# A change to a kernel

A Trainium2 kernel in raw Bass. Each change is traced through the code before it is run; then its result is given, and at the end why.

## The inputs

From the reference program:

~~~python
kernel_name = 'mk_adaln_d1_jaxref_r4_58890e'
_drawn_inputs = setup_inputs
def setup_inputs(seed: int=0):
    np.random.seed(seed)
    _w = jnp.asarray
    def _L0_attn_setup():
        import jax, jax.numpy as jnp
        import numpy as np
        B, T, EMB, HEADS = (4, 512, 256, 16)
        CHUNK = EMB // HEADS
        key = jax.random.key(seed)
        kx, kq, kk, kv, ku = jax.random.split(key, 5)
        s = CHUNK ** (-0.5)
        return {'x': jax.random.normal(kx, (B, T, EMB), jnp.float32), 'Wq': jax.random.normal(kq, (CHUNK, CHUNK), jnp.float32) * s, 'Wk': jax.random.normal(kk, (CHUNK, CHUNK), jnp.float32) * s, 'Wv': jax.random.normal(kv, (CHUNK, CHUNK), jnp.float32) * s, 'Wu': jax.random.normal(ku, (EMB, EMB), jnp.float32) * EMB ** (-0.5), 'bu': jnp.zeros((EMB,), jnp.float32)}
    _L0_attn_in = _L0_attn_setup()
    def _L0_ffn_setup():
        import jax, jax.numpy as jnp
        import numpy as np
        E = 16
        K = 4
        NG = 4
        TG = 2
        SCALE = 2.5
        NORM_TOPK = True
        H = 256
        I = 128
        SH_I = I * 2
        B, S = (2, 512)
        key = jax.random.key(seed)
        ks = jax.random.split(key, 9)
        def w(k, shape, fan_in):
            return jax.random.normal(k, shape, jnp.float32) * (1.0 / np.sqrt(fan_in))
        return {'hidden_states': jax.random.normal(ks[0], (B, S, H), jnp.float32), 'gate_w': w(ks[1], (E, H), H), 'gate_bias': jnp.zeros((E,), jnp.float32), 'Wg': w(ks[2], (E, I, H), H), 'Wu': w(ks[3], (E, I, H), H), 'Wd': w(ks[4], (E, H, I), I), 'Ws_g': w(ks[5], (SH_I, H), H), 'Ws_u': w(ks[6], (SH_I, H), H), 'Ws_d': w(ks[7], (H, SH_I), SH_I)}
    _L0_ffn_in = _L0_ffn_setup()
    _L0_c = _w((lambda *s: np.random.randn(*s).astype(np.float32) * 0.05)(1, 256))
    _L0_wmod = _w((lambda *s: np.random.randn(*s).astype(np.float32) * 0.05)(256, 6 * 256) * 256 ** (-0.5))
    _d = {'L0_attn_x': _L0_attn_in['x'], 'L0_attn_Wq': _L0_attn_in['Wq'], 'L0_attn_Wk': _L0_attn_in['Wk'], 'L0_attn_Wv': _L0_attn_in['Wv'], 'L0_attn_Wu': _L0_attn_in['Wu'], 'L0_attn_bu': _L0_attn_in['bu'], 'L0_ffn_gate_w': _L0_ffn_in['gate_w'], 'L0_ffn_gate_bias': _L0_ffn_in['gate_bias'], 'L0_ffn_Wg': _L0_ffn_in['Wg'], 'L0_ffn_Wu': _L0_ffn_in['Wu'], 'L0_ffn_Wd': _L0_ffn_in['Wd'], 'L0_ffn_Ws_g': _L0_ffn_in['Ws_g'], 'L0_ffn_Ws_u': _L0_ffn_in['Ws_u'], 'L0_ffn_Ws_d': _L0_ffn_in['Ws_d'], 'L0_c': _L0_c, 'L0_wmod': _L0_wmod}
    _x0 = _d['L0_attn_x']
    _d['L0_attn_x'] = jax.random.normal(jax.random.fold_in(jax.random.key(seed), 1), (1, 4096, 256), dtype=_x0.dtype)
    del _x0
    return _d
def setup_inputs(seed=0):
    import zlib
    import numpy as np
    out = dict(_drawn_inputs(seed))
    spreads = {'L0_attn_bu': (0.0, 0.1), 'L0_ffn_gate_bias': (0.0, 0.1)}
    factors = {}
    for name, (base, spread) in spreads.items():
        noise = np.random.default_rng([zlib.crc32(name.encode()), seed]).standard_normal(out[name].shape)
        drawn = base * np.exp(spread * noise) if base else spread * noise
        out[name] = jnp.asarray(drawn.astype(out[name].dtype))
    for name, factor in factors.items():
        out[name] = (out[name] * factor).astype(out[name].dtype)
    return out
~~~

## The kernel

This version passes the check below. Parts that the changes do not touch are left out, as marked.

~~~python
import itertools
from contextlib import ExitStack
import concourse.bass as bass
from concourse import mybir
F32 = mybir.dt.float32
F32R = mybir.dt.float32r
BF16 = mybir.dt.bfloat16
I32 = mybir.dt.int32
ALU = mybir.AluOpType
ACT = mybir.ActivationFunctionType
AX_X = mybir.AxisListType.X
P = 128
T = 4096
D = 256
H = 16
C = D // H
NS = D // P
NT = T // P
BW = 512
NB = T // BW
TPB = BW // P
# ... lines 22 to 25 left out
HG = H // NG4
RG = P // 2
ROWS = 3 * C
SROWS = ROWS + 1
VC = C + 1
E = 16
TOPK = 4
NG = 4
TG = 2
RSCALE = 2.5
I = 128
U = E + 2
WU = 2 * NS * I + D
EPG = E // NG
# ... lines 40 to 53 stand in the diff
        sp.wait_ge(t["s_recips"], 16 * n)
    sp.dma_start(t["lc"][:, :], d["sums"][0, n].rearrange("a (q m) -> (a q) m", m=HG * BW // P)).then_inc(t["s_lc"], 16)
def reciprocals(dve, t, n):
    dve.wait_ge(t["s_lc"], 16 * (n + 1))
    dve.reciprocal(t["lc"][:, :], t["lc"][:, :]).then_inc(t["s_recip"], 1)
def reciprocals_out(sp, t, d, n):
    sp.wait_ge(t["s_recip"], n + 1)
    sp.dma_start(d["sums"][1, n].rearrange("a (q m) -> (a q) m", m=HG * BW // P), t["lc"][:, :]).then_inc(t["s_recips"], 16)
def reciprocals_in(sp, t, d, n):
    sp.wait_ge(t["s_recips"], 16 * (n + 1))
    if n:
        sp.wait_ge(t["s_ym"], n)
    for a in range(HG):
        sp.dma_start(t["lb"][32 * a:32 * (a + 1), :], d["sums"][1, n, a:a + 1, :].broadcast_to([32, BW])
# ... lines 68 to 81 stand in the diff
    if b:
        eng.wait_ge(t["s_xg"], 16 * b)
    eng.dma_start(x_of(t, b), d["x"].rearrange("a (n p) c -> p (a n) c", p=P)[:, n:n + TPB, :]).then_inc(t["s_xg"], 16)
def x_of(t, b):
    return t["x"][:, TPB * (b % XR):TPB * (b % XR) + TPB, :]
def biased(pool, t, b):
    pool.wait_ge(t["s_xg"], 16 * (b + 1))
    pool.tensor_tensor(x_of(t, b), x_of(t, b), t["gab"][:, D:2 * D].unsqueeze(1).broadcast_to([P, TPB, D]),
                       ALU.add).then_inc(t["s_xb"], 1)
# ... lines 91 to 94 left out
def load_k_part(eng, t, d, G, ab, part, c0, c1, which):
    rows = d["ks"][part % 2, HG * C * G:HG * C * (G + 1), c0:c1]
    r0 = RG * ab + C * part
    eng.dma_start(t["K"][G % 2][r0:r0 + C, :, c0:c1].bitcast(F32),
                  rows.rearrange("(p g c) n -> g c p n", g=2, c=C)[ab]).then_inc(which, 16)
def load_q(eng, t, d, n):
    G, j = BLOCKS[n]
    for ab in range(2):
        for part in range(3):
            rows = d["qs"][part // 2, HG * C * G:HG * C * (G + 1), j * BW:(j + 1) * BW]
            r0 = RG * ab + C * part
            eng.dma_start(t["Q"][r0:r0 + C, n % QR, :, :].bitcast(F32),
                          rows.rearrange("(p g c) n -> g c p n", g=2, c=C)[ab]).then_inc(t["s_q"][n % QR], 16)
def stored(eng, t, c):
    eng.wait_ge(t["s_store"][c % 4], 16 * (c // 4 + 1))
def prepare(nc, t, d):
    with ExitStack() as ctx:
        def sb(name, shape, dt):
            return ctx.enter_context(nc.sbuf_tensor(name, shape, dt))
        def sem(name):
            return ctx.enter_context(nc.semaphore(name))
# ... lines 116 to 122 left out
        wrep = sb("wrep", [P, 3, C], F32)
        onb = t["od"][:, 0, 0:P].rearrange("p (h o) -> p h o", o=C)
        swap = t["gab"][:, 0:2 * P].rearrange("p (s n) -> p s n", n=P)
# ... lines 126 to 131 stand in the diff
        ve = sb("ve", [P, NT], F32)
        rstd = sb("rstd", [P, NT], F32)
        half = sb("half", [P, NT], F32)
        grow = t["od"][0:1, 0, :]
        burow = t["od"][0:1, 1, NT * 6:NT * 6 + D]
        gbt, gtmp = x[:, 0:3, :], x[0:1, TPB:TPB + 3, :]
        scolb = t["beyond"][:, 0:NS * P].rearrange("p (s n) -> p s n", n=P)
        t["ones"] = t["lb"][0:1, :]
# ... lines 140 to 144 left out
        modr = ctx.enter_context(nc.psum_tensor("modr", [P, BW], F32))
        s_c, s_wm, s_wr, s_bu = sem("c_in"), sem("wmod_in"), sem("wrep_in"), sem("bu_in")
        s_wm2 = sem("wmod_rest_in")
        s_x = [sem(f"x_in{g}") for g in range(4)]
        s_store = t["s_store"]
        s_pool, s_const, s_dve = sem("pool_chain"), sem("constants"), sem("dve_chain")
        s_silu, s_modp, s_mod = sem("silu_c"), sem("mod_psum"), sem("mod_ready")
        s_grow, s_bc, s_ve, s_rstd, s_xn = sem("ga_row"), sem("ga_bcast"), sem("ve"), sem("rstd"), sem("xn")
        s_ones, s_wide = sem("ones_row"), sem("silu_c_wide")
        s_tp, s_hT, s_wbd = sem("transposed"), sem("hT_ready"), sem("wbd_ready")
        s_qk, s_hi, s_lo = sem("qk_psum"), sem("high_part"), sem("low_part")
        s_vp, s_vc, s_v1 = sem("v_psum"), sem("v_copied"), sem("v_ones")
        GT = NT // 4
        chunks = [(b, 0, w) for b in range(NB) for w in range(2)] + [(0, 1, w) for w in range(2)]
        with nc.Block() as block:
            @block.sync
            def _(sp):
# ... lines 162 to 175 left out
                for c, (b, s, w) in enumerate(chunks):
# ... lines 177 to 180 left out
                    if c == 5:
                        stored(sp, t, 0)
# ... lines 183 to 188 stand in the diff
                def link(ins):
                    n[0] += 1
                    ins.then_inc(s_pool, 1)
                    pool.wait_ge(s_pool, n[0])
                def select(out, op, fill, base, pattern, channels):
                    link(pool.affine_select(out=out, in_=out, compare_op=op, fill=fill, base=base,
# ... lines 195 to 203 left out
                def power(g):
                    pool.wait_ge(s_ve, g + 1)
                    c0, c1 = g * GT, (g + 1) * GT
                    pool.tensor_tensor(rstd[:, c0:c1], ve[:, c0:c1], half[:, c0:c1], ALU.pow).then_inc(s_rstd, 1)
                    pool.wait_ge(s_rstd, g + 1)
# ... lines 209 to 226 left out
            def _(dve):
# ... lines 228 to 235 left out
                for w in range(3):
                    ins = dve.scalar_tensor_tensor(
                        out=wbd[:, w, :].rearrange("p (h o) -> p h o", o=C), in0=onb[:, :, :],
                        scalar=scale if w < 2 else 1.0, in1=wrep[:, w, :].unsqueeze(1).broadcast_to([P, P // C, C]),
                        op0=ALU.mult, op1=ALU.mult)
                ins.then_inc(s_wbd, 1)
                def modulation():
                    dve.wait_ge(s_modp, 1)
                    link(dve.tensor_copy(t["mod"][:, 0:4], modp[:, 0:4]))
# ... lines 245 to 252 stand in the diff
                    yield from floor_gate(gtmp[:, 0, :], gtmp)
                    yield dve.tensor_copy(grow[:, 0:D], gtmp[:, 0, :])
                    dve.wait_ge(s_bu, 16)
                    dve.tensor_tensor(grow[:, D:2 * D], gtmp[:, 0, :], burow[:, :], ALU.mult).then_inc(s_mod, 1)
                def floor_gate(src, b):
                    yield dve.tensor_scalar(b[:, 1, :], src, -1.0, None, ALU.mult)
                    yield dve.tensor_tensor(b[:, 1, :], b[:, 1, :], src, ALU.max)
                    yield dve.tensor_scalar(b[:, 2, :], src, 0.0, 2.0, ALU.is_ge, ALU.mult)
# ... lines 261 to 263 left out
                def statistics(g):
# ... lines 265 to 272 left out
                    dve.tensor_scalar(ve[:, ts[0]:ts[-1] + 1], mv[:, ts[0]:ts[-1] + 1, 1], EPS, None,
                                      ALU.add).then_inc(s_ve, 1)
                def normalised(b):
# ... lines 276 to 278 left out
                    for i in range(TPB * b, TPB * (b + 1)):
                        dve.tensor_scalar(xn[:, b % 2, i % TPB, :], x[:, i, :], mv[:, i, 0:1], rstd[:, i:i + 1],
                                          ALU.subtract, ALU.mult).then_inc(s_xn, 1)
# ... lines 282 to 307 left out
            def _(act):
# ... lines 309 to 315 left out
                act.wait_ge(s_mod, 1)
# ... lines 317 to 330 left out
                for c, (b, s, w) in enumerate(chunks):
# ... lines 332 to 336 left out
                    act.activation(hl[:, c % PR, 0, :], qk[c % QKR][:, :], ACT.Copy).then_inc(s_hi, 1)
# ... lines 338 to 340 left out
            def _(pe):
# ... lines 342 to 369 left out
                def gate_columns():
                    pe.wait_ge(s_wm2, 16)
                    pe.wait_ge(s_mod, 1)
# ... lines 373 to 398 left out
                pe.wait_ge(s_mod, 2)
# ... lines 400 to 415 left out
BLOCKS = [(G, j) for G in range(NG4) for j in (range(NB) if G % 2 == 0 else range(NB - 1, -1, -1))]
STEPS = [(G, j, k) for G, j in BLOCKS for k in key_order(j)]
FIRST = [i for i, step in enumerate(STEPS) if i == 0 or STEPS[i - 1][:2] != step[:2]]
LAST = [i - 1 for i in FIRST[1:]] + [len(STEPS) - 1]
NUMBER = {gj: n for n, gj in enumerate(BLOCKS)}
# ... lines 421 to 424 left out
    c0 = query_start(*STEPS[s][1:])
    return [(max(c0, h), h + BW // 2) for h in (0, BW // 2) if c0 < h + BW // 2]
# ... lines 427 to 433 stand in the diff
def clock(now):
    s = min(int(now), len(STEPS) - 1)
    return BEGINS[s] + (now - s) * (BEGINS[s + 1] - BEGINS[s])
def attention_order():
    jobs = []
    for n, (G, j) in enumerate(BLOCKS):
# ... lines 440 to 450 left out
    events, turned, chain = [], [], []
    ring, sent, asked, weighed = [0], [0], [0], [0]
    def fill(times):
        i = sum({"ST": 2, "X": 1}.get(kind, 0) for kind, e in events)
        events.append(("FILL", (i, times)))
# ... lines 456 to 459 left out
    def scores(now, most=len(jobs)):
        until = sent[0] + most
        while sent[0] < min(until, len(jobs)) and target(now) >= sent[0] + 1 - 1e-6:
            x, first, last = jobs[sent[0]]
# ... lines 464 to 473 left out
    def closing(now):
        before = len(events)
# ... lines 476 to 480 left out
        while chain and chain[0][0] <= clock(now):
            events.append(chain.pop(0)[1])
        return 1 if one else len(jobs)
    def weigh(now, upto_piece):
        while weighed[0] < upto_piece:
            s, h = pieces[weighed[0]]
            events.append(("PV", (s, h)))
            weighed[0] += 1
# ... lines 489 to 495 stand in the diff
    cut_at = cut_at[:3 * U]
# ... lines 497 to 501 left out
    for s, (G, j, k) in enumerate(STEPS):
        if s == K1_AT[0]:
            events.append(("K1", None))
# ... lines 505 to 511 stand in the diff
            events.append(("K", (0, K0_AT.index(s), None)))
        if s == WU_AT:
# ... lines 514 to 532 left out
        for u, at in enumerate(cut_at, NX):
            if s == at - 3:
                events.append(("WL", u))
            if s == at:
# ... lines 537 to 547 stand in the diff
        weigh(s, PIECES_BEFORE[s - 1] + 1 if s >= 1 else 0)
        scores(s + 1, closing(s + 1))
    weigh(len(STEPS), len(pieces))
    closing(len(STEPS) + 99)
    assert sent[0] == len(jobs) and not turned and not chain
    return events
def attend(nc, t, d):
    with ExitStack() as ctx:
        def sb(name, shape, dt):
            return ctx.enter_context(nc.sbuf_tensor(name, shape, dt))
        def sem(name):
            return ctx.enter_context(nc.semaphore("at_" + name))
# ... lines 560 to 566 left out
        od = t["od"]
# ... lines 568 to 570 left out
        S = [ctx.enter_context(nc.psum_tensor(f"S{i}", [P, 2, BW], F32)) for i in range(S_RING)]
        ST = [ctx.enter_context(nc.psum_tensor(f"ST{i}", [P, BW], F32)) for i in range(ST_BANKS)]
        O = ctx.enter_context(nc.psum_tensor("O", [P, BW], F32))
        s_piece = t["s_piece"]
        s_k = [None] + [sem(f"k{G}_in") for G in range(1, NG4)]
        s_q = t["s_q"]
        s_m = [sem(f"m_in{i}") for i in range(2)]
        s_ones, s_zero = t["s_ones"], sem("o_zero")
        s_full, s_free, s_nm = sem("s_full"), sem("s_free"), sem("nm_full")
        s_st, s_exp, s_pv, s_od = sem("st_full"), sem("exp_done"), sem("pv_done"), sem("od_done")
        s_tri = sem("triangle_cleared")
        s_pad, s_pads = sem("pad_made"), sem("pads_out")
        s_wl, s_wp, s_ws = sem("w_in"), sem("w_parts"), sem("w_out")
# ... lines 584 to 586 left out
        for kind, e in events:
# ... lines 588 to 594 left out
            def need(name, which, value):
                if value > reached.get(name, 0):
                    reached[name] = value
                    eng.wait_ge(which, value)
# ... lines 599 to 601 left out
        with nc.Block() as block:
            @block.sync
            def _(sp):
# ... lines 605 to 611 left out
                for kind, e in events:
                    if kind == "K1":
                        need("ones", s_ones[0], 16 * 2)
                        for g in range(2):
                            row = RG * g + ROWS
# ... lines 617 to 623 left out
                    elif kind == "L3":
                        reciprocals_out(sp, t, d, e)
                    elif kind == "L4":
                        reciprocals_in(sp, t, d, e)
                    elif kind == "L5":
                        heads_placed(sp, t, e, *BLOCKS[e])
                    elif kind == "LW":
# ... lines 631 to 636 stand in the diff
                        G, i, _ = e
                        if G > 1:
                            need("st", s_st, turns_upto(LAST[NB * (G - 1) - 1]))
                            need("ws", s_ws, 32 * NX)
                        if G:
                            load_k_part(sp, t, d, G, i // 3, i % 3, 0, T, s_k[G])
# ... lines 643 to 650 left out
                    elif kind == "M":
                        need("free", s_free, ring_of[("MT", e)] + 1)
                        for ab in range(2):
                            row = RG * ab + ROWS
# ... lines 655 to 679 left out
            def _(pool):
                need = needs(pool)
                for kind, e in events:
# ... lines 683 to 686 left out
                    elif kind == "PAD":
                        need("wl", s_wl, 16 * NX)
                        pool.memset(pad[:, 0:D + E], 0.0).then_inc(s_pad, 1)
                        pool.iota(pad[:, D + E:D + E + TPB * NG], [[P, TPB], [0, NG]], base=2 * T,
                                  channel_multiplier=1, allow_small_or_imprecise_dtypes=True).then_inc(s_pad, 1)
                    elif kind == "WP":
# ... lines 693 to 695 left out
                        if gated:
                            pool.tensor_tensor(wraw[:, :], wraw[:, :], t["gbB"][:, :], ALU.mult).then_inc(s_wp, 1)
# ... lines 698 to 701 left out
                    elif kind == "ST" and e[1] == 1:
                        s = e[0]
                        G, j, k = STEPS[s]
                        if k >= TPB * j:
# ... lines 706 to 708 left out
                            pool.affine_select(out=tri, in_=tri, compare_op=ALU.is_ge, fill=0.0, base=0,
                                               pattern=[[0, HG], [1, P]], channel_multiplier=-1).then_inc(s_tri, 1)
            @block.tensor
            def _(pe):
# ... lines 713 to 720 left out
                for kind, e in events:
                    if kind == "S":
                        slot, (n, p, r, c, w), first = e
                        G, j = BLOCKS[n]
# ... lines 725 to 745 left out
                    elif kind == "ST":
                        s, p = e
                        G, j, k = STEPS[s]
# ... lines 749 to 771 left out
                    elif kind == "PV":
                        s, h = e
                        G, j, k = STEPS[s]
# ... lines 775 to 795 left out
            def _(act):
                need = needs(act)
                for kind, e in events:
                    if kind == "ST":
                        s, p = e
                        G, j, k = STEPS[s]
# ... lines 802 to 809 left out
                    elif kind == "X":
                        i = turn_of["X", e]
                        need("st", s_st, i + 1)
                        need("wp", s_wp, 3 * e)
# ... lines 814 to 822 stand in the diff
                dve.memset(O[:, :], 0.0).then_inc(s_zero, 1)
                for kind, e in events:
                    if kind == "S":
                        slot, (n, p, r, c, w), first = e
                        need("full", s_full, slot + 1)
                        if first and n >= 2:
# ... lines 829 to 850 left out
                            dve.tensor_tensor(t["wu"][:, s, :], t["wu"][:, s, :], t["gab"][:, 0:D], ALU.mult
                                              ).then_inc(t["s_wus"], 1)
def project(nc, t, d, whole):
    with ExitStack() as ctx:
        def sb(name, shape, dt):
            return ctx.enter_context(nc.sbuf_tensor(name, shape, dt))
        def sem(name):
            return whole.enter_context(nc.semaphore(name))
        wu, gwT = t["wu"], t["gwT"]
# ... lines 860 to 866 left out
        r = t["routing"]
        pj = [ctx.enter_context(nc.psum_tensor(f"pj{i}", [P, BW], F32)) for i in range(2)]
        tpx = [ctx.enter_context(nc.psum_tensor(f"tpx{i}", [P, BW], F32)) for i in range(2)]
        gl = [ctx.enter_context(nc.psum_tensor(f"gl{i}", [P, BW], F32)) for i in range(2)]
        s_wu, s_wus, s_gw, s_bias = t["s_wu"], t["s_wus"], t["s_gw"], sem("bias_in")
        s_x1 = [sem("x1_out_first"), sem("x1_out_rest")]
        s_dve, s_half = sem("dve_chain2"), sem("half_ready")
        s_pj, s_x1r = sem("pj"), sem("x1_ready")
        s_ve, s_rstd, s_xn, s_tpx, s_h2 = sem("ve_ready"), sem("rstd_ready"), sem("xn_ready"), sem("tpx"), sem("h2_ready")
        s_route, s_pool = sem("router_chain"), sem("pool_chain2")
        s_gl, s_sig, s_mask, s_place = sem("gl"), sem("sigmoid"), sem("chosen"), sem("place")
        s_rows = sem("rows_ready")
        t["s_sig"], t["s_x1"], t["s_rows"] = s_sig, s_x1, s_rows
        s_xb, s_yT = t["s_xb"], t["s_yT"]
        s_const, s_xm, s_mul = sem("route_constants"), sem("x_normed"), sem("x_scaled")
        xe = t["xe"]
# ... lines 883 to 901 stand in the diff
                        sp.wait_ge(s_xm, TPB * (b - XR + 1))
                        load_x(sp, t, d, b)
        def scalar(act):
            act.dma_start(r["bias"], d["gbias"].unsqueeze(0).broadcast_to([P, E])).then_inc(s_bias, 16)
            def sigmoid(g):
                act.wait_ge(s_gl, g + 1)
                act.activation(r["scores"][g], gl[g][:, 0:QT * E].rearrange("p (a n) -> p a n", n=E),
                               ACT.Sigmoid).then_inc(s_sig, 1)
            def normalised(b):
                act.wait_ge(s_rstd, b + 1)
                act.wait_ge(s_pj, 2 * min(b + 2, NB))
                for i in range(TPB):
                    act.activation(xe[:, TPB * b + i, 0:D], x_of(t, b)[:, i, :], ACT.Identity,
                                   scale=rstd[:, b % 2, i:i + 1], bias=down[:, b % 2, i:i + 1]).then_inc(s_xm, 1)
            def normed(b):
                for s in range(NS):
                    act.wait_ge(s_tpx, NS * b + s + 1)
                    act.activation(h2[:, b % 2, s, :], tpx[s][:, :], ACT.Copy).then_inc(s_h2, 1)
                act.wait_ge(s_x1r, 2 * (b + 1))
                act.dma_start(d["x1"][b], x_of(t, b).rearrange("p a n -> p (a n)")).then_inc(s_x1[min(b, 1)], 16)
            for k in range(steps_in):
                if 0 <= k - 1 < NB:
                    normalised(k - 1)
                if 0 <= k - 2 < NB:
                    normed(k - 2)
                if k in (6, 10):
                    sigmoid((k - 6) // 4)
            act.wait_ge(s_bias, 16)
            act.wait_ge(s_x1[0], 16)
            act.wait_ge(s_x1[1], 16 * (NB - 1))
        def gpsimd(pool):
            n = [0]
            def link(ins):
                n[0] += 1
                ins.then_inc(s_pool, 1)
# ... lines 937 to 953 left out
            link(pool.affine_select(out=r["upto4"], in_=r["upto4"], compare_op=ALU.is_ge, fill=0.0,
                                    base=0, pattern=[[1, NG], [-1, NG]], channel_multiplier=0))
            pool.memset(r["carry"][:, 0, :], 0.0).then_inc(s_const, 1)
            def power(b):
                pool.wait_ge(s_ve, b + 1)
                pool.tensor_scalar(down[:, b % 2, :], mv[:, b % 2, :, 0], -1.0, None, ALU.mult)
# ... lines 960 to 972 stand in the diff
            n = [0]
# ... lines 974 to 988 left out
            def residual(b):
                dve.wait_ge(s_xb, b + 1)
                for i in range(2):
                    dve.wait_ge(s_pj, 2 * b + i + 1)
                    x = x_of(t, b)[:, 2 * i:2 * i + 2, :]
                    dve.tensor_tensor(x, x, pj[i][:, :].rearrange("p (a n) -> p a n", a=2),
                                      ALU.add).then_inc(s_x1r, 1)
                    route(3)
                dve.wait_ge(s_x1r, 2 * b + 2)
                for i in range(TPB):
                    dve.bn_stats(stats[:, b % 2, i, :], x_of(t, b)[:, i, :]).then_inc(s_dve, 1)
# ... lines 1000 to 1005 left out
                dve.tensor_scalar(ve[:, b % 2, :], mv[:, b % 2, :, 1], EPS, None, ALU.add).then_inc(s_ve, 1)
            def modulated(b):
# ... lines 1008 to 1011 left out
                dve.tensor_tensor(rows, rows, t["modB"][:, 1, :].unsqueeze(1).broadcast_to([P, TPB, D]),
                                  ALU.mult).then_inc(s_mul, 1)
                route(5)
                dve.wait_ge(s_mul, b + 1)
                dve.tensor_tensor(rows, rows, t["modB"][:, 0, :].unsqueeze(1).broadcast_to([P, TPB, D]),
                                  ALU.add).then_inc(s_xn, 1)
                route(5)
            def routed():
                dve.wait_ge(s_sig, 1)
                dve.wait_ge(s_bias, 16)
# ... lines 1022 to 1032 stand in the diff
                if k == 6:
                    routing["left"] = routed()
            route(6 * NT)
            dve.nop().then_inc(s_rows, 1)
        def tensor(pe):
            def proj(b):
                pe.wait_ge(s_yT, 16 * HG * (len(BLOCKS) - NB + b + 1))
# ... lines 1040 to 1069 left out
            for k in range(steps_in):
# ... lines 1071 to 1076 left out
                if k == 7:
                    pe.wait_ge(s_const, 1)
                    pe.wait_ge(s_mask, 1)
                    count_places(pe, t, 0, gl[0][:, QT * E:QT * (E + 2 * NG)]).then_inc(s_place, 1)
    return sync, scalar, gpsimd, vector, tensor
QT = 4 * TPB
# ... lines 1083 to 1157 left out
def place_rows(dve, t, g, counted):
    r = t["routing"]
    place, both, later = r["place"], r["both"], r["later"]
    within, sums = (counted[:, i * QT * NG:(i + 1) * QT * NG].rearrange("p (t e) -> p t e", e=NG) for i in range(2))
# ... lines 1162 to 1184 left out
    over, ntile, upto4, cum, past = (r[k] for k in ("over", "ntile", "upto4", "cum", "past"))
# ... lines 1186 to 1202 left out
    yield dve.scalar_tensor_tensor(out=r["row_f"], in0=r["skip"], scalar=float(BW), in1=r["row_f"],
                                   op0=ALU.mult, op1=ALU.add)
# ... lines 1205 to 1214 left out
def experts(nc, t, d, project_sync, project_scalar, project_gpsimd, project_vector, project_tensor):
# ... lines 1216 to 1219 left out
    for q, (kind, x) in enumerate(jobs):
# ... lines 1221 to 1230 left out
    for q, k, last in items:
# ... lines 1232 to 1240 left out
    with ExitStack() as ctx:
        def sb(name, shape, dt):
            return ctx.enter_context(nc.sbuf_tensor(name, shape, dt))
        def sem(name):
            return ctx.enter_context(nc.semaphore("ex_" + name))
        whi, wlo, xe = t["whi"], t["wlo"], t["xe"]
        xs = sb("xs", [P, TPB, XW], F32)
        xb = xs[:, :, 0:D]
# ... lines 1249 to 1263 left out
        ring = len(yab)
# ... lines 1265 to 1273 left out
        s_xs, s_xb, s_cws = sem("tile_in"), sem("block_in"), sem("cw_out")
        s_cwb = [sem(f"cw_in{k}") for k in range(EPG)]
        s_yab = [sem(f"pair_in{i}") for i in range(6)]
        s_sc, s_out, s_part = sem("rows_out"), sem("block_out"), sem("part_taken")
        s_tp, s_tpf, s_hi = sem("turned"), sem("turned_read"), sem("high")
        s_u, s_d, s_sg, s_pr, s_ahi, s_act = sem("up"), sem("down"), sem("silu"), sem("product"), sem("act_high"), sem("act_low")
        s_cu, s_z, s_pick, s_slot, s_idt = sem("weighted_up"), sem("z_ready"), sem("picked"), sem("slot_sum"), sem("slots")
        s_wu, s_wd, s_gx, s_pre, s_ab, s_sum = sem("up_copied"), sem("down_copied"), sem("gated"), sem("started"), sem("pair_a"), sem("summed")
        s_route, s_mask, s_table = sem("router_chain"), sem("chosen"), sem("table_ready")
        s_sig, s_x1, s_rows = t["s_sig"], t["s_x1"], t["s_rows"]
        def needs(eng):
            reached = {}
            def need(name, which, value):
                if value > reached.get(name, 0):
                    reached[name] = value
                    eng.wait_ge(which, value)
            return need
        with nc.Block() as block:
            @block.sync
            def _(sp):
                project_sync(sp)
                need = needs(sp)
                def load_block(b):
# ... lines 1297 to 1300 left out
                    sp.dma_start(xb, d["x1"][b].rearrange("p (i c) -> p i c", c=D)).then_inc(s_xb, 16)
                def load_tile(r):
# ... lines 1303 to 1308 left out
                    row = sp.value_load(t["tile_row"][0:1, r:r + 1], min_val=0, max_val=NG * T)
                    sp.dma_start(xs[:, :, :], d["lists"][bass.ds(row, BW), :].rearrange("(i p) c -> p i c", p=P)
                                 ).then_inc(s_xs, 16)
                def weights(r):
                    need("tpf", s_tpf, use_of[("C", job_of[("R", r)])] + 1)
                    sp.dma_start(d["cwt"][E * r:E * r + E, :], zw[:, :]).then_inc(s_cws, 16)
# ... lines 1315 to 1317 left out
                    row = sp.value_load(t["tile_cw"][0:1, r:r + 1], min_val=0, max_val=E * NTILES - EPG)
                    for k in range(EPG):
                        need("cu", s_cu, EPG * (r - 1) + k + 1)
                        src = d["cwt"][k:E * NTILES - EPG + k + 1, :][bass.ds(row, 1), :]
                        sp.dma_start(cwb[:, k, :], src.broadcast_to([P, BW])).then_inc(s_cwb[k], 16)
# ... lines 1323 to 1329 left out
                def store(b):
                    need("sum", s_sum, 2 * b + 2)
                    n = TPB * (NB - 1 - b)
                    sp.dma_start(d["out"][n:n + TPB, :, :].rearrange("i p c -> p i c"),
                                 xe[:, TPB * b:TPB * b + TPB, 0:D]).then_inc(s_out, 16)
                need("sig", s_sig, 2)
                need("x1", s_x1[0], 16)
                need("x1rest", s_x1[1], 16 * (NB - 1))
                for b in range(FIRST_S):
                    load_block(b)
                need("table", s_table, 1)
                load_tile(0)
                for r in range(NTILES):
# ... lines 1343 to 1353 left out
            def _(pool):
# ... lines 1355 to 1390 left out
                last = EPG * NTILES - 1
# ... lines 1392 to 1410 left out
            def _(pe):
# ... lines 1412 to 1437 left out
                def up(it):
                    q, k, last = items[it]
# ... lines 1440 to 1456 left out
                def down(it):
                    q, k, last = items[it]
# ... lines 1459 to 1533 left out
            def _(dve):
# ... lines 1535 to 1558 left out
                def begin(b):
# ... lines 1560 to 1566 left out
                    dve.tensor_tensor(rows, rows, xb, ALU.add).then_inc(s_pre, 1)
                def take(q):
                    kind, x = jobs[q]
                    need("tp", s_tp, written[("B", q)])
                    if kind == "S":
                        need("pre", s_pre, x + 1)
                        rows = xe[:, TPB * x:TPB * x + TPB, 0:D]
                        dve.tensor_tensor(rows, rows, tok, ALU.add).then_inc(s_tpf, 1)
# ... lines 1575 to 1582 left out
                def combine(h):
# ... lines 1584 to 1586 left out
                    dve.tensor_tensor(rows, rows, yab[h % ring][:, :, 0:D], ALU.add).then_inc(s_ab, 1)
                    need("ab", s_ab, h + 1)
                    dve.tensor_tensor(rows, rows, yab[h % ring][:, :, D:2 * D], ALU.add).then_inc(s_sum, 1)
# ... lines 1590 to 1607 left out
                for it, (q, k, last) in enumerate(items):
# ... lines 1609 to 1613 left out
                    if kind == "R":
                        need(f"cwb{k}", s_cwb[k], 16 * (x + 1))
                        m = tile_items.index(it)
                        dve.tensor_tensor(up, up, cwb[:, k, :], ALU.mult).then_inc(s_cu, 1)
                        need("cu", s_cu, m + 1)
                    need("sg", s_sg, it + 1)
                    dve.tensor_tensor(sg[:, it % 2, :], sg[:, it % 2, :], up, ALU.mult).then_inc(s_pr, 1)
# ... lines 1621 to 1637 left out
def build(nc, d):
    with ExitStack() as ctx:
        def sb(c, name, shape, dt):
            return c.enter_context(nc.sbuf_tensor(name, shape, dt))
# ... lines 1642 to 1647 left out
        big = sb(ctx, "big", [P, NT * XW], F32)
        t["h2"] = big[:, 0:NT * D].rearrange("p (b s n) -> p b s n", s=NS, n=BW)
# ... lines 1650 to 1668 stand in the diff
                t["maskh"] = sb(early, "maskh", [P, 2, P], BF16)
                t["wbd"] = sb(early, "wbd", [P, 3, P], F32)
                t["Q"] = sb(early, "Q", [P, QR, HG // 2, BW], F32R)
# ... lines 1672 to 1691 left out
def kernel(**inputs):
# ... lines 1693 to 1700 left out
    arrays = {
        "x": a["L0_attn_x"], "c": a["L0_c"], "wmod": a["L0_wmod"], "bu": a["L0_attn_bu"],
        "wrep": _np.tile(_np.stack([a[f"L0_attn_W{w}"].T for w in "qkv"], axis=1), (P // C, 1, 1)),
        "WuT": a["L0_attn_Wu"].T, "gwT": a["L0_ffn_gate_w"].T, "gbias": a["L0_ffn_gate_bias"],
# ... lines 1705 to 1708 left out
    nc = _bacc.Bacc("TRN2", target_bir_lowering=False, num_devices=1)
    d = {k[3:]: nc.dram_tensor(k, v.shape, mybir.dt.from_np(v.dtype), kind="ExternalInput").ap()
# ... lines 1711 to 1716 stand in the diff
        d[name] = nc.dram_tensor(name + "_parts", [U, P, WU], F32).ap()
    d["lists"] = nc.dram_tensor("lists", [NG * T + BW, XW], F32).ap()
    d["yr"] = nc.dram_tensor("yr", [2 * T + BW, D], F32).ap()
    d["cwt"] = nc.dram_tensor("cwt", [E * NTILES, BW], F32).ap()
    out = nc.dram_tensor("out_0", _OUT[0], mybir.dt.from_np(_np.dtype(_OUT[1])), kind="ExternalOutput").ap()
# ... lines 1722 to 1725 left out
~~~

## The check

Each version is built for the chip and then run in the instruction-level simulator with its race detector on. The run must end, and the outputs must be finite and agree with the reference within bounds. A version can fail by a data race, a semaphore race, a deadlock, NaN or inf, wrong values, a read of memory that it has not written, or a refusal by the build. The simulator fills memory that was never written with NaN and refuses most reads of bytes that still belong to an earlier tile. The race detector takes semaphore waits and drains, with what follows from them, as order. Queue order serves between TensorE's matmuls and transposes, except in the row-tile case below; on another engine it does not order a compute instruction's write after an earlier compute instruction's read, whatever the distance. It also counts as data races, when nothing orders them, two engines on one PSUM bank and 32-partition quadrant, reads included; two matmuls from different row tiles of one tiling mode into one bank and quadrant; and two Pool instructions in which different Q7 cores both read or both write the same 16 partitions, the cores being counted from each operand's start partition. A wait on an engine's compute instruction covers its earlier compute instructions. Most reads of SBUF or PSUM bytes last written under another tensor's name are refused, padding included.

## Change 1, to the kernel above

~~~diff
--- before.py
+++ after.py
@@ -40,14 +40,15 @@
 XW = D + E + NG
 NTILES = (T * TG + NG * (BW - 1)) // BW
 FILLS = (NG * T + BW) // P
-XR = 7
-FRONT = XR * TPB * D + NS * D + NS * E
+XR = 6
+FRONT = XR * TPB * D + NS * D + NS * E + 2 * D
+ODR = 3
 def row_of_ones(eng, t, slot, g):
     row = RG * g + ROWS
     return eng.dma_start(t["K"][slot][row:row + 1, :, :].rearrange("a p (m n) -> a (p m) n", n=BW).bitcast(F32),
                          t["ones"][0:1, :].unsqueeze(1).broadcast_to([1, HG // 2 * NB, BW]))
 def sums_out(sp, t, d, n):
-    sp.dma_start(d["sums"][0, n], t["od"][C:P:32, n % 2, :]).then_inc(t["s_sums"], 16)
+    sp.dma_start(d["sums"][0, n], t["od"][C:P:32, n % ODR, :]).then_inc(t["s_sums"], 16)
 def sums_in(sp, t, d, n):
     sp.wait_ge(t["s_sums"], 16 * (n + 1))
     if n:
@@ -68,14 +69,14 @@
                      ).then_inc(t["s_lb"], 16)
 def scaled_heads(pool, t, n):
     pool.wait_ge(t["s_lb"], 16 * HG * (n + 1))
-    pool.tensor_tensor(t["od"][:, n % 2, :], t["od"][:, n % 2, :], t["lb"][:, :], ALU.mult).then_inc(t["s_ym"], 1)
+    pool.tensor_tensor(t["od"][:, n % ODR, :], t["od"][:, n % ODR, :], t["lb"][:, :], ALU.mult).then_inc(t["s_ym"], 1)
 def heads_placed(sp, t, n, G, j):
     sp.wait_ge(t["s_ym"], n + 1)
     if n:
         sp.wait_ge(t["s_yT"], 16 * HG * n)
     for a in range(HG):
         row = HG * C * (G % 2) + C * a
-        sp.dma_start(t["yT"][row:row + C, NB - 1 - j, G // 2, :], t["od"][32 * a:32 * a + C, n % 2, :]
+        sp.dma_start(t["yT"][row:row + C, NB - 1 - j, G // 2, :], t["od"][32 * a:32 * a + C, n % ODR, :]
                      ).then_inc(t["s_yT"], 16)
 def load_x(eng, t, d, b):
     n = TPB * (NB - 1 - b)
@@ -126,6 +127,7 @@
         wbd = t["wbd"]
         hT = t["h2"]
         V = t["V"]
+        modB = t["od"][:, 2, :].rearrange("p (k n) -> p k n", n=D)
         xn = sb("xn", [P, 2, TPB, D], F32)
         stats = t["od"][:, 1, 0:NT * 6].rearrange("p (i n) -> p i n", n=6)
         mv = sb("mv", [P, NT, 2], F32)
@@ -183,6 +185,8 @@
                         load_q(sp, t, d, 0)
                         stored(sp, t, 1)
                         load_k(sp, t, d, 0, 0, BW, t["s_piece"][0])
+                sp.wait_ge(s_mod, 2)
+                sp.dma_start(d["modrow"], modB[0:1, :, :].rearrange("a k n -> a (k n)")).then_inc(t["s_modrow"], 16)
             @block.gpsimd
             def _(pool):
                 n = [0]
@@ -245,8 +249,8 @@
                     dve.tensor_scalar(t["mod"][:, 2:4], t["mod"][:, 2:4], 1.0, None, ALU.add).then_inc(s_mod, 1)
                 def gates():
                     dve.wait_ge(s_modp, 2)
-                    yield dve.tensor_copy(t["modB"][:, 0, :], modr[:, 0:D])
-                    yield dve.tensor_scalar(t["modB"][:, 1, :], modr[:, D:2 * D], 1.0, None, ALU.add)
+                    yield dve.tensor_copy(modB[:, 0, :], modr[:, 0:D])
+                    yield dve.tensor_scalar(modB[:, 1, :], modr[:, D:2 * D], 1.0, None, ALU.add)
                     yield from floor_gate(modp[:, 0:D], gbt)
                     yield dve.tensor_copy(t["gbB"][:, :], gbt[:, 0, :])
                     yield dve.tensor_copy(gtmp[:, 0, :], modp[0:1, D:2 * D])
@@ -427,7 +431,7 @@
 PIECES_BEFORE = [sum(len(halves(i)) for i in range(s)) for s in range(len(STEPS) + 1)]
 DIAGONALS_BEFORE = [sum(k >= TPB * j for G, j, k in STEPS[:s]) for s in range(len(STEPS) + 1)]
 CHAIN = (("L1", 2.0), ("L2", 4.5), ("RL", 7.0), ("L3", 7.2), ("L4", 9.5), ("YM", 12.5), ("L5", 14.0))
-CARRIED = 2
+CHAIN_OF = {len(BLOCKS) - 2: 5, len(BLOCKS) - 1: 0}
 WU_AT = FIRST[3 * NB] + 40
 X_AT = [WU_AT + 6 * (b + 1) for b in range(XR)]
 BEGINS = [sum(0.65 + 2.1 * (BW - query_start(j, k)) / BW for G, j, k in STEPS[:s]) for s in range(len(STEPS) + 1)]
@@ -489,7 +493,7 @@
             if s in LAST and h == len(halves(s)) - 1:
                 events.append(("OD", LAST.index(s)))
                 n = LAST.index(s)
-                chain.extend((clock(now) + after, (kind, n)) for kind, after in CHAIN if n < len(BLOCKS) - CARRIED)
+                chain.extend((clock(now) + after, (kind, n)) for kind, after in CHAIN[:CHAIN_OF.get(n, len(CHAIN))])
                 chain.sort(key=lambda x: x[0])
     cut_at = [s for n, (G, j) in enumerate(BLOCKS) for s in range(FIRST[n] + 9, FIRST[n] + TPB * (j + 1) - 2, 4)
               if s > LATE_AT[-1] + 6]
@@ -505,7 +509,7 @@
         if s in K1_AT:
             events.append(("K", (1, K1_AT.index(s), None)))
         for G2 in (2, 3):
-            first = LAST[NUMBER[(G2 - 2, 7 if G2 == 2 else 0)]] + 4
+            first = LAST[NUMBER[(G2 - 2, 7 if G2 == 2 else 0)]] + (4 if G2 == 2 else 40)
             if 0 <= s - first < 6:
                 events.append(("K", (G2, s - first, None)))
         if s in K0_AT:
@@ -537,11 +541,15 @@
                 events.append(("WP", u))
             if s == at + 3:
                 events.append(("WS", u))
+        if s >= FIRST[-2]:
+            fill(1 if s < FIRST[-1] else 2)
         if s >= 2 and s - 2 in LAST:
             weigh(s, PIECES_BEFORE[s - 1])
         events.append(("ST", (s, 0)))
         weigh(s, PIECES_BEFORE[s - 1] if s >= 2 else 0)
         scores(s + 0.5, closing(s + 0.5))
+        if s >= FIRST[-2]:
+            fill(1 if s < FIRST[-1] else 2)
         events.append(("ST", (s, 1)))
         if s in LAST:
             ask(LAST.index(s) + 1)
@@ -631,6 +639,9 @@
                         need("st", s_st, turns_upto(LAST[3 * NB - 1]))
                         sp.dma_start(t["wu"], d["WuT"].rearrange("(s p) n -> p s n", p=P)).then_inc(t["s_wu"], 16)
                         sp.dma_start(t["gwT"], d["gwT"].rearrange("(s p) n -> p s n", p=P)).then_inc(t["s_gw"], 16)
+                        need("modrow", t["s_modrow"], 16)
+                        sp.dma_start(t["modB"].rearrange("p k n -> p (k n)"), d["modrow"].broadcast_to([P, 2 * D])
+                                     ).then_inc(t["s_modB"], 16)
                     elif kind == "LX":
                         load_x(sp, t, d, e)
                     elif kind == "K":
@@ -814,9 +825,11 @@
                         act.activation(wraw[:, :], ST[i % ST_BANKS][:, 0:D], ACT.Copy).then_inc(s_wl, 16)
                     elif kind == "OD":
                         need("pv", s_pv, PIECES_BEFORE[LAST[e] + 1])
-                        if e >= 2:
-                            need("yT", t["s_yT"], 16 * HG * (e - 1))
-                        act.activation(od[:, e % 2, :], O[:, :], ACT.Copy).then_inc(s_od, 1)
+                        if e >= ODR:
+                            need("yT", t["s_yT"], 16 * HG * (e - ODR + 1))
+                        if e == 2:
+                            need("modrow", t["s_modrow"], 16)
+                        act.activation(od[:, e % ODR, :], O[:, :], ACT.Copy).then_inc(s_od, 1)
             @block.vector
             def _(dve):
                 need = needs(dve)
@@ -883,19 +896,19 @@
         steps_in = NB + 3
         late, last = len(BLOCKS) - 2, len(BLOCKS) - 1
         def sync(sp):
-            sums_out(sp, t, d, late)
-            sums_in(sp, t, d, late)
             sums_out(sp, t, d, last)
-            reciprocals_out(sp, t, d, late)
-            reciprocals_in(sp, t, d, late)
-            sums_in(sp, t, d, last)
-            heads_placed(sp, t, late, *BLOCKS[late])
-            reciprocals_out(sp, t, d, last)
-            reciprocals_in(sp, t, d, last)
-            heads_placed(sp, t, last, *BLOCKS[last])
             for i, u in enumerate([E, E + 1, *range(E)]):
                 sp.dma_start(t["whi"][:, u, :].bitcast(F32), d["whi"][u]).then_inc(t["s_w"][0 if i < 2 else 1], 16)
                 sp.dma_start(t["wlo"][:, u, :].bitcast(F32), d["wlo"][u]).then_inc(t["s_w"][0 if i < 2 else 1], 16)
+                if i == 2:
+                    sums_in(sp, t, d, last)
+                if i == 4:
+                    heads_placed(sp, t, late, *BLOCKS[late])
+                    reciprocals_out(sp, t, d, last)
+                if i == 6:
+                    reciprocals_in(sp, t, d, last)
+                if i == 9:
+                    heads_placed(sp, t, last, *BLOCKS[last])
                 if i == 7:
                     for b in range(XR, NB):
                         sp.wait_ge(s_x1[0], 16)
@@ -960,13 +973,14 @@
                 link(pool.tensor_tensor(rstd[:, b % 2, :], ve[:, b % 2, :], half[:, :], ALU.pow))
                 pool.tensor_tensor(down[:, b % 2, :], down[:, b % 2, :], rstd[:, b % 2, :], ALU.mult
                                    ).then_inc(s_rstd, 1)
-            scaled_heads(pool, t, late)
-            power(0)
-            scaled_heads(pool, t, last)
-            for b in range(1, NB):
+            for b in range(NB):
                 power(b)
-                if b == NB - 2:
-                    biased(pool, t, NB - 1)
+                if b == 0:
+                    scaled_heads(pool, t, late)
+                if b == 2:
+                    scaled_heads(pool, t, last)
+                if b + XR - 2 in range(XR, NB):
+                    biased(pool, t, b + XR - 2)
             pool.wait_ge(s_rows, 1)
             scatter(pool, t, d, 0)
         def vector(dve):
@@ -1022,11 +1036,11 @@
                 yield from choose(dve, t, 0, s_mask)
                 dve.wait_ge(s_place, 1)
                 yield from place_rows(dve, t, 0, gl[0][:, QT * E:QT * (E + 2 * NG)])
-            reciprocals(dve, t, late)
+            dve.wait_ge(t["s_modB"], 16)
             for k in range(steps_in):
                 if k < NB:
                     residual(k)
-                if k == 0:
+                if k == 1:
                     reciprocals(dve, t, last)
                 if 0 <= k - 1 < NB:
                     modulated(k - 1)
@@ -1650,19 +1664,19 @@
         t["beyond"] = big[:, NT * D:NT * XW]
         t["yT"] = t["h2"]
         t["xe"] = big[:, :].rearrange("p (i n) -> p i n", n=XW)
-        for name in ("sums", "lc", "recip", "recips", "lb", "ym", "yT", "wu", "wus", "gw", "xb", "xg"):
+        for name in ("sums", "lc", "recip", "recips", "lb", "ym", "yT", "wu", "wus", "gw", "xb", "xg", "modrow", "modB"):
             t["s_" + name] = ctx.enter_context(nc.semaphore("at_" + name))
         with ExitStack() as mid:
-            t["od"] = sb(mid, "od", [P, 2, BW], F32)
+            t["od"] = sb(mid, "od", [P, ODR, BW], F32)
             t["lb"] = sb(mid, "lb", [P, BW], F32)
             t["lc"] = sb(mid, "lc", [P, HG * BW // P], F32)
             t["gab"] = sb(mid, "gab", [P, 2 * D], F32)
-            t["modB"] = sb(mid, "modB", [P, 2, D], F32)
             with ExitStack() as there:
                 front = sb(there, "front", [P, FRONT], F32)
             t["x"] = front[:, 0:XR * TPB * D].rearrange("p (i n) -> p i n", n=D)
             t["wu"] = front[:, XR * TPB * D:XR * TPB * D + NS * D].rearrange("p (s n) -> p s n", n=D)
-            t["gwT"] = front[:, XR * TPB * D + NS * D:FRONT].rearrange("p (s n) -> p s n", n=E)
+            t["gwT"] = front[:, XR * TPB * D + NS * D:FRONT - 2 * D].rearrange("p (s n) -> p s n", n=E)
+            t["modB"] = front[:, FRONT - 2 * D:FRONT].rearrange("p (k n) -> p k n", n=D)
             with ExitStack() as early:
                 t["K"] = [sb(early, "K0", [P, HG // 2, T], F32R)]
                 t["idh"] = sb(early, "idh", [P, 2, P], BF16)
@@ -1711,6 +1725,7 @@
          for k, v in arrays.items()}
     for name in ("qs", "ks"):
         d[name] = nc.dram_tensor(name, [2, H * C, T], F32).ap()
+    d["modrow"] = nc.dram_tensor("modrow", [1, 2 * D], F32).ap()
     d["sums"] = nc.dram_tensor("sums", [2, len(BLOCKS), HG, BW], F32).ap()
     d["x1"] = nc.dram_tensor("x1", [NB, P, TPB * D], F32).ap()
     for name in ("whi", "wlo"):
~~~

### Trace

**Step 1. The hunks, in order.**
- Constants: `XR` 7→6; `FRONT` gains `2 * D`; `ODR = 3`. `sums_out`, `scaled_heads` and `heads_placed` index `od` by `n % ODR`.
- prepare: local `modB` is `od[:, 2, :]`. `gates` writes it, and sp stores row 0 to DRAM `modrow` after `s_mod >= 2`.
- Event plan: `CARRIED` becomes `CHAIN_OF` (late block 5 events, last block none). The K loads of G2=3 move to +40. FILL events are added from `FIRST[-2]` on.
- attend: LW also loads `t["modB"]` by broadcast. OD waits use `ODR`, with a `modrow` wait at e == 2.
- project: sync reordered among the weight loads; Pool's `scaled_heads` and `biased` moved; DVE waits `s_modB`, and `reciprocals(last)` moves to k == 1.
- build: two semaphores, `od` of 3 slots, `modB` moved into `front`. kernel: DRAM `modrow`.

**Step 2. Space.** Per partition, `od` grows by 512 floats and the separate `modB` of 512 floats goes. `FRONT` = 6·1024 + 512 + 32 + 512 = 7200 floats, against 7712 before. The slices run x 0:6144, wu 6144:6656, gwT 6656:6688, modB 6688:7200. They are disjoint and fill `front`.

**Step 3. Is modB complete before its row leaves?** `gates` writes `modB` on DVE, then ends with the grow multiply `.then_inc(s_mod, 1)`, the second increment. sp waits `s_mod, 2`, and a wait on that instruction covers the earlier DVE writes. Slot 2 of `od` is apart from `onb`/`grow` (slot 0) and `stats`/`burow` (slot 1: columns 0:192 and 192:448). The DMA reads one partition of 512 floats into a [1, 512] DRAM tensor, so the shapes agree.

**Step 4. Can OD(2) overwrite slot 2 too early?** Act performs `need("modrow", t["s_modrow"], 16)` at e == 2 before writing `od[:, 2, :]`. That is the full DMA count, so the read has finished.

**Step 5. The broadcast load.** On sp, LW first waits for the score turns of `LAST[3 * NB - 1]`, the end of G=2, the last user of K slot 0. `front` shares early space with K0; K0 is 2·4096 floats, larger than 7200. It then waits `modrow` 16, so the DRAM row has landed. The load adds 16 to `s_modB`, and project's DVE waits `s_modB, 16` before any `modulated`. The bytes are written and read under the name `front`.

**Step 6. od ring.** OD(e) for e ≥ 3 waits `16 * HG * (e - 2)`, meaning blocks 0..e-3 are placed. For e = 3 that is 64, block 0. For e = 31 it is 16·4·29, block 28, which held slot 31 % 3 = 1. Block 28's L5 is due 14 units after its OD, while 12 + 8 + 4 steps separate OD(28) from OD(31). No cycle appears.

**Step 7. Late chain.** With n = 30, L1, L2, RL, L3 and L4 now run in attend. The removed `sums_out`, `sums_in`, `reciprocals_out`, `reciprocals_in` and DVE `reciprocals` for late correspond to these five. YM and L5 remain in project. L4(30) waits `s_ym` 30, which YM(29) gives in attend. For last, every link is still present: sums_out at the start, sums_in at i=2, reciprocals_out at i=4, reciprocals_in at i=6, heads_placed at i=9.

**Step 8. Could the reordered project deadlock?**
- Pool: power(0), scaled_heads(30), power(1), power(2), scaled_heads(31), biased(6), power(3), biased(7).
- power(0) needs residual(0), and its proj(0) needs 25 placed blocks, all placed in attend.
- sp at i=4 waits `s_ym` 31 from scaled_heads(30), then `s_recip` 32 from DVE at k=1, after residual(1). Residual(1) needs 26 placed blocks.
- sp at i=7 waits for x1 of block 0 and `s_xm`; `normalised(0)` and `normalised(1)` need `s_pj` 4 and 6, not the last placements.
- biased(6) needs load 6, which needs `s_xm` 4; biased(7) needs load 7, which needs `s_xm` 8 from power(1). No cycle.

**Step 9. x ring with six slots.** The load loop at i=7 is `for b in range(XR, NB)`, formerly b=7 only and now b=6 and b=7:
- `sp.wait_ge(s_x1[0], 16)`
- `sp.wait_ge(s_xm, TPB * (b - XR + 1))`
- `load_x(sp, t, d, b)`

b=6 goes to slot 0, which held block 0. Its store increments `s_x1[min(0, 1)]` = `s_x1[0]`, and `s_xm` ≥ 4 covers `normalised(0)`. This reuse is ordered.

b=7 goes to slot 7 % 6 = 1, which held block 1. Is block 1's store finished? That store is `act.dma_start(d["x1"][b], x_of(t, b)...)` with `.then_inc(s_x1[min(b, 1)], 16)`, so for b=1 it raises `s_x1[1]`. sp waits `s_x1[0] >= 16`, which only block 0's store gives.

**Step 10. Does another wait close it?** Act runs k=1: normalised(0); k=2: normalised(1), normed(0) with store 0; k=3: normalised(2), normed(1) with store 1. So `s_xm >= 8` is reached at the start of k=2, before store 1 is issued. `load_x` itself waits `s_xg` 16·7, which is only load 6. The earlier sp waits at i=2, 4 and 6 concern sums, reciprocals, `s_ym` and `s_yT`; `reciprocals(last)` follows DVE's residual(1), not Act's store. The end waits on `s_x1[1]` stand on Act and on sp, later. Nothing has store 1 wait for load 7 either. By the Trainium skill's DMA page, DMAs are ordered only through a wait on the completion semaphore, so sharing engines gives none.

Load 7 therefore writes `x_of` slot 1 while store 1 may still read it. In the old version the single reload was b=7 to slot 0, where `s_x1[0]` was the right semaphore.

**Step 11. Remaining places.** G=3's K loads at +40 to +45 past the end of G=1 fall inside G=2's 144 steps, and each still needs the turns of G=1's last step. The FILL handler's lines are left out. Bias order is 6 then 7 on Pool, matching `residual`'s `s_xb` count.

**Step 12. Weighing.** The unordered pair in step 9 exists on every schedule: the store of block 1 from x slot 1 and the load of block 7 into the same bytes. The race detector should report it even if the timing happened to favour correct values. No certain earlier fault appears in the printed lines. The forecast is a data race in project.

Verdict before the run: it fails with a data race (chance of passing: 5 in 100).

### Result

The version failed with a data race.

~~~text
RaceCondition: Single-core race (core 0)
WRITE(front) without proper synchronization with prior op READ(front) that updates x1_out_rest to 16, but this WRITE only waited on x1_out_rest >= 0. Both are SDMA packets (numbered per (queue, engine) ring, over the whole run, in the order their producers registered them): prior is packets on HWDGE queue of Activation (qActDynamicHW) engines 0,1,2,3,4,5,6,7,8,9,10,11,12,13,14,15 (#4 on engine 0); current is packets on HWDGE queue of SP (qSPDynamicHW) engines 0,1,2,3,4,5,6,7,8,9,10,11,12,13,14,15 (#1046 on engine 0): different DMA queues, and nothing but a waited semaphore orders packets acros [cut]
Prior Instruction I-29936 : ACT DMACopy wait:S[x1_ready]>=4 out=[dt.float32@x1_set+131072:[[1024, 128], [1, 1024]]] in=[dt.float32@front_set+1024:[[7200, 128], [1, 1024]]] queue=qActDynamicHW mode=Copy oob_is_err=True cce_op=AluOpType.bypass single_packet=False ant_dge_precooked=True  update:S[x1_out_rest]+=16
Current Instruction I-23661 :  SP DMACopy wait:S[at_xg]>=112 out=[dt.float32@front_set+1024:[[7200, 128], [256, 4], [1, 256]]] in=[dt.float32@in_x_set:[[256, 128], [32768, 4], [1, 256]]] queue=qSPDynamicHW mode=Copy oob_is_err=True cce_op=AluOpType.bypass single_packet=False ant_dge_precooked=True  update:S[at_xg]+=16
~~~

## Trying a fix

Step 9 found it: the prior Act copy is block 1's store, raising `x1_out_rest`; the SP load waiting `at_xg` ≥ 112 is block 7's, into the same `front` offset 1024. SP needs `s_x1[1]`, and store 2, which shares that semaphore, must be issued only after store 1's 16 counts.

~~~diff
--- before.py
+++ after.py
@@ -912,5 +912,5 @@
                 if i == 7:
                     for b in range(XR, NB):
-                        sp.wait_ge(s_x1[0], 16)
+                        sp.wait_ge(s_x1[b - XR], 16)
                         sp.wait_ge(s_xm, TPB * (b - XR + 1))
                         load_x(sp, t, d, b)
@@ -932,4 +932,6 @@
                     act.activation(h2[:, b % 2, s, :], tpx[s][:, :], ACT.Copy).then_inc(s_h2, 1)
                 act.wait_ge(s_x1r, 2 * (b + 1))
+                if b == 2:
+                    act.wait_ge(s_x1[1], 16)
                 act.dma_start(d["x1"][b], x_of(t, b).rearrange("p a n -> p (a n)")).then_inc(s_x1[min(b, 1)], 16)
             for k in range(steps_in):
~~~

Load 6 still waits for store 0, and load 7 now waits for store 1. Stores 2 to 7 follow Act's wait, so none of their increments can fill or race the count of 16. The totals stay 16 and 112, so the later waits hold. Store 1 needs neither load 6 nor the last placement at i == 9, so no cycle appears. The main risk is a fault in the expert part or in left-out lines that this race hid. Chance of passing: 77 in 100.

The patched version passed the check.

The run confirms that the patch cures the race in the simulator; it was not run on a chip. Load 7 now waits for store 1, and no later store can fill that count. The patch gives up the overlap of stores 1 and 2, and Act's later work waits too; a third semaphore would avoid that. `s_x1[b - XR]` fits two reloads: a smaller `XR` would run past the list.

## Why change 1 failed

By the Trainium skill's DMA page, the completion semaphore at its full count is the order that a kernel author has between DMAs. Ring order does not help here: store 1 is on Activation's queue and load 7 on SP's, and only a wait that follows store 1's completion can keep the load's write after the store's read. Before the change, `XR = 7` left one reload, into block 0's slot, where `s_x1[0]` was the right semaphore. A chip could be harmed: `x1` block 1 could be stored with block 7's input in it (not run).

The trace in hindsight. The forecast of a data race in project was right, and steps 9 and 10 decided it. The message's row of 7200 also agrees with the sum in step 2. Step 5's placing of `front` over K0, and step 11's FILL handler, rested partly on left-out lines. The patched version keeps the reordered project, the three-slot `od` and the `modrow` path, so its pass closes the doubts of steps 3 to 8 for the simulator only.

To carry over. When a ring loses a slot and a reload loop gains a trip, take each new trip, find the previous reader of its slot, and check that the trip comes after that reader's completion, by a wait whose semaphore and count prove it, by a drain, or by what follows from them. The wait that was right for the first trip need not cover the next. If later DMAs raise that semaphore too, check that they cannot fill the count.
